# A change to a kernel

A Trainium2 kernel in Tile for eight cores. Each change is traced through the code before it is run; then its result is given, and at the end why.

## The inputs

From the reference program:

~~~python
kernel_name = 'mk_prb_d1_jaxref_r4_aa847f'
_drawn_inputs = setup_float32
def setup_float32(seed: int=0):
    np.random.seed(seed)
    _w = jnp.asarray
    def _L0_attn_setup():
        import jax, jax.numpy as jnp
        import numpy as np
        import math
        THETA = 500.0
        SCALE = 1.0
        NUM_HEADS = 16
        def apply_rope(t, theta=THETA, scale=SCALE):
            D = t.shape[-1]
            L = t.shape[-2]
            half = D // 2
            freqs = 1.0 / theta ** (jnp.arange(half, dtype=jnp.float32) / half)
            angles = scale * jnp.arange(L, dtype=jnp.float32)[:, None] * freqs[None, :]
            cos = jnp.cos(angles)
            sin = jnp.sin(angles)
            t1, t2 = (t[..., :half], t[..., half:])
            return jnp.concatenate([t1 * cos - t2 * sin, t1 * sin + t2 * cos], axis=-1)
        key = jax.random.key(0)
        k1, k2, k3 = jax.random.split(key, 3)
        B, L, Dm = (2, 1024, 256)
        x = jax.random.normal(k1, (B, L, Dm), dtype=jnp.float32)
        w_qkv = jax.random.normal(k2, (Dm, 3 * Dm), dtype=jnp.float32) * (1.0 / math.sqrt(Dm))
        b_qkv = jnp.zeros((3 * Dm,), dtype=jnp.float32)
        w_out = jax.random.normal(k3, (Dm, Dm), dtype=jnp.float32) * (1.0 / math.sqrt(Dm))
        b_out = jnp.zeros((Dm,), dtype=jnp.float32)
        return {'x': x, 'w_qkv': w_qkv, 'b_qkv': b_qkv, 'w_out': w_out, 'b_out': b_out}
    _L0_attn_in = _L0_attn_setup()
    def _L0_ffn_setup():
        import jax, jax.numpy as jnp
        import numpy as np
        B, S, D, T = (4, 1024, 256, 8)
        key = jax.random.key(0)
        k1, k2, k3, k4 = jax.random.split(key, 4)
        x = jax.random.normal(k1, (B, S, D), dtype=jnp.float32)
        tile_sigs = jax.random.normal(k2, (T, D), dtype=jnp.float32)
        bound = 1.0 / np.sqrt(D)
        W = jax.random.uniform(k3, (T, D, D), minval=-bound, maxval=bound, dtype=jnp.float32)
        b = jax.random.uniform(k4, (T, D), minval=-bound, maxval=bound, dtype=jnp.float32)
        return {'x': x, 'tile_sigs': tile_sigs, 'W': W, 'b': b}
    _L0_ffn_in = _L0_ffn_setup()
    _d = {'L0_attn_x': _L0_attn_in['x'], 'L0_attn_w_qkv': _L0_attn_in['w_qkv'], 'L0_attn_b_qkv': _L0_attn_in['b_qkv'], 'L0_attn_w_out': _L0_attn_in['w_out'], 'L0_attn_b_out': _L0_attn_in['b_out'], 'L0_ffn_tile_sigs': _L0_ffn_in['tile_sigs'], 'L0_ffn_W': _L0_ffn_in['W'], 'L0_ffn_b': _L0_ffn_in['b']}
    _x0 = _d['L0_attn_x']
    _d['L0_attn_x'] = jax.random.normal(jax.random.fold_in(jax.random.key(0), 1), (2, 2048, 256), dtype=_x0.dtype)
    del _x0
    return _d
def setup_float32(seed=0):
    import zlib
    import numpy as np
    out = dict(_drawn_inputs(seed))
    spreads = {'L0_attn_b_qkv': (0.0, 0.1), 'L0_attn_b_out': (0.0, 0.1)}
    factors = {}
    for name, (base, spread) in spreads.items():
        noise = np.random.default_rng([zlib.crc32(name.encode()), seed]).standard_normal(out[name].shape)
        drawn = base * np.exp(spread * noise) if base else spread * noise
        out[name] = jnp.asarray(drawn.astype(out[name].dtype))
    for name, factor in factors.items():
        out[name] = (out[name] * factor).astype(out[name].dtype)
    return out
def setup_inputs():
    return {k: jnp.asarray(v).astype(jnp.bfloat16) for k, v in setup_float32(0).items()}
~~~

## The kernel

This version passes the check below.

~~~python
import numpy as np
import ml_dtypes
from contextlib import ExitStack
import concourse.bass as bass
import concourse.tile as tile
from concourse import mybir
from concourse.replica_groups import get_cc_xor_peer_info
dt = mybir.dt
A = mybir.AluOpType
AF = mybir.ActivationFunctionType
BF = dt.bfloat16
F32 = dt.float32
PSUM = bass.MemoryType.PSUM
ET = mybir.EngineType
L = 2048
D = 256
H = 16
NCH = 4
QB = 256
SAFE = 57600.0
BLK = ((0, 256), (256, 128), (384, 128))
NB = len(BLK)
def input_shard_spec():
    return {"L0_attn_x": ("core_a", None, None)}
def _rope_table():
    half = 8
    freqs = (1.0 / np.float32(500.0) ** (np.arange(half, dtype=np.float32) / np.float32(half))).astype(np.float32)
    ang = (np.arange(L, dtype=np.float32)[:, None] * freqs[None, :]).astype(np.float32)
    cos, sin = np.cos(ang), np.sin(ang)
    i = np.arange(128) % 8
    blk = (np.arange(128) % 32) // 8
    tab = np.empty((NCH, 128, 512), np.float32)
    for g in range(NCH):
        tok = np.concatenate([g * 512 + 4 * np.arange(128) + j for j in range(4)])
        c, s = cos[tok].T[i], sin[tok].T[i]
        b = blk[:, None]
        tab[g] = np.where(b < 2, c, np.where(b == 2, s, -s))
    return tab.astype(ml_dtypes.bfloat16)
def _rope_sum():
    m = np.zeros((128, 128), np.float32)
    for s in range(4):
        for i in range(8):
            for ob, ibs in ((0, (0, 3)), (1, (1, 2)), (2, (1, 2)), (3, (0, 3))):
                for ib in ibs:
                    m[32 * s + 8 * ib + i, 32 * s + 8 * ob + i] = 1.0
    return m.astype(ml_dtypes.bfloat16)
def kernel(tc, ins, outs):
    nc = tc.nc
    x = ins["L0_attn_x"][0]
    wqkv = ins["L0_attn_w_qkv"]
    bqkv = ins["L0_attn_b_qkv"]
    wout = ins["L0_attn_w_out"]
    bout = ins["L0_attn_b_out"]
    sigs = ins["L0_ffn_tile_sigs"]
    W = ins["L0_ffn_W"]
    fb = ins["L0_ffn_b"]
    out = outs[0]
    tk_d = nc.inline_tensor(_rope_table(), name="ropetab")
    cm = np.zeros((128, 416), np.float32)
    cm[:, 0:128] = np.eye(128)
    cm = cm.astype(ml_dtypes.bfloat16)
    even = (np.arange(128) // 32) % 2 == 0
    cm[:, 128:256] = _rope_sum() * even
    cm[:, 256:384] = _rope_sum() * ~even
    cm[:, 384:416] = (np.arange(128)[:, None] // 32) == (np.arange(32)[None, :] % 4)
    cm_d = nc.inline_tensor(cm, name="cmats")
    im = np.zeros((128, 16), np.float32)
    im[:, 0:8] = np.arange(8)
    im[:, 8] = np.arange(128) % 32 >= 16
    im[:, 10] = 1e-5
    for h in range(4):
        im[:, 12 + h] = np.arange(128) // 32 == h
    iota_d = nc.inline_tensor(im, name="iota8")
    with ExitStack() as es:
        cp = es.enter_context(tc.tile_pool(name="const", bufs=1))
        wk = es.enter_context(tc.tile_pool(name="work", bufs=2))
        pp = es.enter_context(tc.tile_pool(name="pbuf", bufs=7))
        ps = es.enter_context(tc.tile_pool(name="ps", bufs=2, space=PSUM))
        pa = es.enter_context(tc.tile_pool(name="pa", bufs=2, space=PSUM))
        pacc = es.enter_context(tc.tile_pool(name="pacc", bufs=1, space=PSUM))
        def aux(shape=(128, 512), dtype=F32):
            return pa.tile(list(shape), dtype, name="aux", tag="aux")
        es.enter_context(tc.manual_schedule(engines={ET.PE, ET.DVE, ET.Pool, ET.Activation}))
        pid = nc.sync.partition_id()
        xs = [cp.tile([128, 4, D], BF, name=f"xs{g}") for g in range(NCH)]
        tk = [cp.tile([128, 512], BF, name=f"tk{g}") for g in range(NCH)]
        chunk = [(pid + g) % 4 for g in range(NCH)]
        def load_x(g):
            nc.sync.dma_start(out=xs[g][:], in_=x[bass.ds(chunk[g] * 512, 512), :].rearrange("(p j) d -> p j d", j=4))
        def load_tk(g):
            nc.sync.dma_start(out=tk[g][:], in_=tk_d[bass.ds(chunk[g], 1), :, :][0])
        cmt = cp.tile([128, 416], BF, name="cmt")
        ident = cmt[:, 0:128]
        rsum = [cmt[:, 128:256], cmt[:, 256:384]]
        bones = cmt[:, 384:416]
        wq_s = cp.tile([128, 2, 768], BF, name="wq_s")
        bq1 = cp.tile([1, 768], BF, name="bq1")
        im_s = cp.tile([128, 16], F32, name="im_s")
        iota = im_s[:, 0:8]
        for hx in range(2):
            nc.sync.dma_start(out=xs[0][:, 2 * hx:2 * hx + 2],
                              in_=x[bass.ds(chunk[0] * 512, 512), :].rearrange("(p j) d -> p j d", j=4)[:, 2 * hx:2 * hx + 2])
        nc.scalar.dma_start(out=wq_s[:, :, 0:512], in_=wqkv[:, 0:512].rearrange("(c p) n -> p c n", p=128))
        nc.scalar.dma_start(out=bq1[:], in_=bqkv[:].unsqueeze(0))
        nc.scalar.dma_start(out=im_s[:], in_=iota_d[:, :])
        nc.scalar.dma_start(out=cmt[:], in_=cm_d[:, :])
        load_tk(0)
        nc.sync.dma_start(out=wq_s[:, :, 512:768], in_=wqkv[:, 512:768].rearrange("(c p) n -> p c n", p=128))
        warm = cp.tile([128, 512], BF, name="warm")
        nc.vector.memset(warm[:], 1.0)
        ones = cp.tile([128, 128], BF, name="ones_s")
        nc.vector.memset(ones[:], 1.0)
        mhalf = cp.tile([128, 4], F32, name="mhalf")
        nc.gpsimd.memset(mhalf[:], -0.5)
        for g in range(1, NCH):
            load_x(g)
            load_tk(g)
        sg_s = cp.tile([8, D], BF, name="sg_s")
        nc.sync.dma_start(out=sg_s[:], in_=sigs[:, :])
        wo = cp.tile([128, 2, D], BF, name="wo")
        nc.sync.dma_start(out=wo[:], in_=wout[:, :].rearrange("(c p) n -> p c n", p=128))
        w2 = cp.tile([128, 2, 8, D], BF, name="w2")
        for c in range(2):
            nc.sync.dma_start(out=w2[:, c], in_=W[:, c * 128:(c + 1) * 128, :].rearrange("t p e -> p t e"))
        fb9 = cp.tile([128, D], BF, name="fb9")
        ohx = cp.tile([128, 4, 128], BF, name="ohx")
        ohT = cp.tile([128, 4, 128], BF, name="ohT")
        bo1 = cp.tile([1, D], BF, name="bo1")
        vt = [cp.tile([128, 4, H, 32], BF, name=f"vt{g}") for g in range(NCH)]
        kT = [cp.tile([128, 4, 512], BF, name=f"kT{g}") for g in range(NCH)]
        qzu = [cp.tile([128, 4, 512], BF, name=f"qz{u}") for u in range(2)]
        xnT = [cp.tile([128, 2, 512], BF, name=f"xnT{g}") for g in range(NCH)]
        mv0 = cp.tile([128, 4, 2], F32, name="mv0")
        bcol = cp.tile([128, 8], F32, name="bcol")
        wE = cp.tile([128, 2, 2, H, 2, 16], BF, name="wE")
        bE = cp.tile([1, 2, H, 2, 16], BF, name="bE")
        def dup_view(t, off):
            return t[:, off:off + 256].rearrange("p (h i) -> p h i", h=H).unsqueeze(2).to_broadcast([t.shape[0], H, 2, 16])
        for w in range(2):
            nc.gpsimd.tensor_copy(bE[:, w], dup_view(bq1, 256 * w))
        wEf = wE[:].rearrange("p c w h a i -> p c w (h a i)")
        bEf = bE[:].rearrange("p w h a i -> p w (h a i)")
        xnb = [cp.tile([128, 4, D], BF, name=f"xnb{g}") for g in range(NCH)]
        def ln_stats(g, js, mv):
            st = wk.tile([128, 4, 6], F32, name="st")
            for j in js:
                nc.vector.bn_stats(st[:, j], xs[g][:, j])
            for j in js:
                nc.vector.bn_aggr(mv[:, j], st[:, j])
        def ln_pool(g, js, mv):
            a, b = js[0], js[-1] + 1
            n = b - a
            ve = wk.tile([128, 4], F32, name="ve")
            nc.gpsimd.tensor_scalar(ve[:, 0:n], mv[:, a:b, 1], 1.0, 1e-5, A.mult, A.add)
            rstd = wk.tile([128, 4], F32, name="rstd")
            nc.gpsimd.tensor_tensor(rstd[:, 0:n], ve[:, 0:n], mhalf[:, 0:n], A.pow)
            nm = wk.tile([128, 4], F32, name="nm")
            nc.gpsimd.tensor_tensor(nm[:, 0:n], mv[:, a:b, 0], rstd[:, 0:n], A.mult)
            nc.gpsimd.tensor_scalar(nm[:, 0:n], nm[:, 0:n], -1.0, 0.0, A.mult, A.add)
            for i, j in enumerate(js):
                nc.gpsimd.tensor_scalar(xnb[g][:, j], xs[g][:, j], rstd[:, i:i + 1], nm[:, i:i + 1], A.mult, A.add)
        mvg = {g: cp.tile([128, 4, 2], F32, name=f"mvg{g}") for g in range(1, NCH)}
        def ln_steps(g):
            out = [lambda j=j: ln_stats(g, (j,), mvg[g]) for j in range(4)]
            out.append(lambda: (ln_pool(g, range(4), mvg[g]), vones(g)))
            return out
        def transp(dst, src, js):
            n = len(js)
            tp = aux((128, 2, n, 128), BF)
            for c in range(2):
                for i, j in enumerate(js):
                    nc.tensor.transpose(tp[:, c, i], src[:, j, c * 128:(c + 1) * 128], ident)
            nc.vector.tensor_copy(dst[:, :, js[0] * 128:(js[-1] + 1) * 128], tp[:].rearrange("p c j t -> p c (j t)"))
        def proj_k(g, c, t0=0, t1=512):
            kp = aux((128, t1 - t0))
            for dc in range(2):
                nc.tensor.matmul(kp[:], wEf[:, dc, 1, 128 * c:128 * (c + 1)], xnT[g][:, dc, t0:t1], start=dc == 0, stop=dc == 1)
            nc.vector.scalar_tensor_tensor(kT[g][:, c, t0:t1], kp[:], bcol[:, 4 + c:5 + c], tk[g][:, t0:t1], A.add, A.mult)
        qub = {}
        def proj_q(c, b):
            t0, t1 = b * QB, (b + 1) * QB
            qp = aux((128, QB))
            for dc in range(2):
                nc.tensor.matmul(qp[:], wEf[:, dc, 0, 128 * c:128 * (c + 1)], xnT[0][:, dc, t0:t1], start=dc == 0, stop=dc == 1)
            qub[c, b] = cp.tile([128, QB], BF, name=f"qu{c}_{b}")
            nc.vector.scalar_tensor_tensor(qub[c, b][:], qp[:], bcol[:, c:c + 1], tk[0][:, t0:t1], A.add, A.mult)
        def rope_q(c, b, fast=False):
            t0, t1 = b * QB, (b + 1) * QB
            q2 = aux((128, 2, QB))
            for u in range(2):
                nc.tensor.matmul(q2[:, u], rsum[u], qub[c, b][:], start=True, stop=True)
            if fast:
                nc.vector.tensor_copy(qzu[0][:, c, t0:t1], q2[:, 0])
                nc.scalar.copy(qzu[1][:, c, t0:t1], q2[:, 1])
            else:
                for u in range(2):
                    nc.vector.tensor_copy(qzu[u][:, c, t0:t1], q2[:, u])
        def proj_v(g, jp):
            vp = aux((128, 2, 256))
            for jj in range(2):
                j = 2 * jp + jj
                for dc in range(2):
                    nc.tensor.matmul(vp[:, jj], xnT[g][:, dc, j * 128:(j + 1) * 128], wq_s[:, dc, 512:768], start=dc == 0, stop=dc == 1)
            nc.vector.tensor_copy(vt[g][:, 2 * jp:2 * jp + 2, :, 0:16], vp[:].rearrange("p j (h i) -> p j h i", h=H))
        def vones(g):
            nc.gpsimd.memset(vt[g][:, :, :, 16:32], 1.0)
        def bias_cols():
            bp = aux((128, 8))
            for w in range(2):
                for c in range(4):
                    nc.tensor.matmul(bp[:, 4 * w + c:4 * w + c + 1], bEf[:, w, 128 * c:128 * (c + 1)], ones[0:1, 0:1], start=True, stop=True)
            return bp
        base = cp.tile([128, 4, D], F32, name="base")
        oh = cp.tile([128, 4, 8], F32, name="oh")
        sT = cp.tile([128, 2, 8], BF, name="sT")
        xT = cp.tile([128, 2, 512], BF, name="xT")
        nmean = cp.tile([128, 4], F32, name="nmean")
        ssum = cp.tile([128, 8], F32, name="ssum")
        sgn = cp.tile([8, D], BF, name="sgn")
        sgl = cp.tile([8, D], BF, name="sgl")
        def ffn_init():
            nc.gpsimd.memset(fb9[:], 0.0)
            nc.gpsimd.memset(ohx[:], 0.0)
            nc.gpsimd.memset(ohx[:, :, 0:1], 1.0)
            nc.sync.dma_start(out=fb9[1:9, :], in_=fb[:, :])
            nc.sync.dma_start(out=bo1[:], in_=bout[:].unsqueeze(0))
            nc.vector.tensor_scalar(sgn[:], sg_s[:], 0.0, None, A.is_gt)
            nc.vector.tensor_scalar(sgl[:], sg_s[:], 0.0, None, A.is_lt)
            nc.vector.tensor_tensor(sgn[:], sgn[:], sgl[:], A.subtract)
        def ffn_sign():
            sp = aux((128, 2, 8), BF)
            for c in range(2):
                nc.tensor.transpose(sp[:, c], sgn[:, c * 128:(c + 1) * 128], ident[0:8, 0:8])
            nc.vector.tensor_copy(sT[:], sp[:])
        scr = cp.tile([128, 4, 8], F32, name="scr")
        m8 = cp.tile([128, 4, 8], F32, name="m8")
        i8 = cp.tile([128, 4, 8], dt.uint32, name="i8")
        fi = cp.tile([128, 4], F32, name="fi")
        def route_a():
            rp = aux((128, 5, 8))
            for c in range(2):
                nc.tensor.matmul(rp[:, 4], ones[:], sT[:, c], start=c == 0, stop=c == 1)
            for j in range(4):
                for c in range(2):
                    nc.tensor.matmul(rp[:, j], xT[:, c, j * 128:(j + 1) * 128], sT[:, c], start=c == 0, stop=c == 1)
            nc.vector.tensor_copy(ssum[:], rp[:, 4])
            nc.vector.tensor_scalar(nmean[:], mv0[:, :, 0], -1.0, None, A.mult)
            for j in range(4):
                nc.vector.scalar_tensor_tensor(scr[:, j], ssum[:], nmean[:, j:j + 1], rp[:, j], A.mult, A.add)
        def route_b():
            for j in range(4):
                nc.vector.max_with_indices(m8[:, j], i8[:, j], scr[:, j])
        def route_c():
            nc.vector.tensor_copy(fi[:], i8[:, :, 0])
            for j in range(4):
                nc.vector.tensor_scalar(oh[:, j], iota, fi[:, j:j + 1], None, A.is_equal)
            nc.vector.tensor_copy(ohx[:, :, 1:9], oh[:])
        def ffn_oht():
            op = aux((128, 4, 128), BF)
            for j in range(4):
                nc.tensor.transpose(op[:, j], ohx[:, j], ident)
            nc.vector.tensor_copy(ohT[:], op[:])
        def ffn_part(j, q):
            yp = aux((128, 2, 256))
            for dc in range(2):
                nc.tensor.matmul(yp[:], xnT[0][:, dc, j * 128:(j + 1) * 128], w2[:, dc, 2 * q:2 * q + 2], start=dc == 0, stop=dc == 1)
            for u in range(2):
                t = 2 * q + u
                prev = xs[0][:, j] if t == 0 else base[:, j]
                nc.vector.scalar_tensor_tensor(base[:, j], yp[:, u], oh[:, j, t:t + 1], prev, A.mult, A.add)
        bvc = cp.tile([128, 2], BF, name="bvc")
        def out_bias_a():
            bvp = aux((128, 2))
            for c in range(2):
                nc.tensor.matmul(bvp[:, c:c + 1], bq1[:, 512 + 128 * c:640 + 128 * c], ones[0:1, 0:1], start=True, stop=True)
            nc.vector.tensor_copy(bvc[:], bvp[:])
        def out_bias_b():
            bop = aux((1, 256))
            for c in range(2):
                nc.tensor.matmul(bop[:], bvc[:, c:c + 1], wo[:, c], start=c == 0, stop=c == 1)
            nc.vector.tensor_tensor(fb9[0:1, :], bop[:], bo1[:], A.add)
        def tiles_of(qn, jp):
            return (2 * jp, 2 * jp + 1) if qn == 256 else (0, 1, 2, 3)
        def attn_unit(b, g, c, jp, sp):
            q0, qn = BLK[b]
            sc = ps.tile([128, 1024], F32, name="slot", tag="slot")
            for t, j in enumerate(tiles_of(qn, jp)):
                for r in range(2):
                    nc.tensor.matmul(
                        sc[:, r * 512 + t * qn:r * 512 + (t + 1) * qn],
                        kT[g][64 * r:64 * r + 64, c, j * 128:(j + 1) * 128],
                        qzu[sp][64 * r:64 * r + 64, c, q0:q0 + qn],
                        start=True, stop=True, tile_position=(64 * r, 0))
            p = pp.tile([128, 1024], BF, name="pexp")
            nc.scalar.activation(p[:], sc[:], AF.Exp, scale=0.25)
            return p
        def attn_pv(acc, p2, b, g, c, jp):
            qn = BLK[b][1]
            for t, j in enumerate(tiles_of(qn, jp)):
                for s in range(4):
                    u = s // 2
                    nc.tensor.matmul(
                        acc[32 * s:32 * s + 32, c * qn:(c + 1) * qn],
                        vt[g][:, j, 4 * c + s],
                        p2[s % 2][:, u * 512 + t * qn:u * 512 + (t + 1) * qn],
                        start=(g == 0 and j == 0 and c * qn % 512 == 0),
                        stop=(g == NCH - 1 and j == 3),
                        tile_position=(0, 32 * s), skip_group_check=True)
        oN = {}
        aSb = {}
        def grab(acc, b, c):
            qn = BLK[b][1]
            aSb[b, c] = cp.tile([128, qn], BF, name=f"aS{b}_{c}")
            nc.vector.tensor_copy(aSb[b, c][:], acc[:, c * qn:(c + 1) * qn])
        def norm_c(b, *cs):
            nh = BLK[b][1] // 128
            n = len(cs)
            tp = aux((128, n, nh, 128), BF)
            for i, c in enumerate(cs):
                for h in range(nh):
                    nc.tensor.transpose(tp[:, i, h], aSb[b, c][:, h * 128:(h + 1) * 128], ident)
            rl = wk.tile([128, n, nh, 4], F32, name="rl")
            if cs[0] == 0:
                oN[b] = cp.tile([128, nh, 4, 4, 16], BF, name=f"oN{b}")
            tv = tp[:].rearrange("p n h (s e) -> p (n h s) e", s=4)
            rv_ = rl[:].rearrange("p n h s -> p (n h s)")
            nc.vector.reciprocal(rv_, tv[:, :, 16])
            for i, c in enumerate(cs):
                nc.vector.tensor_tensor(oN[b][:, :, c], tp[:, i].rearrange("p h (s e) -> p h s e", s=4)[:, :, :, 0:16],
                                        rl[:, i].unsqueeze(3).to_broadcast([128, nh, 4, 16]), A.mult)
        oT = {}
        def back_t(b, *ccs):
            nh = BLK[b][1] // 128
            n = len(ccs)
            tp = aux((128, n, nh, 128), BF)
            for i, cc in enumerate(ccs):
                for h in range(nh):
                    nc.tensor.transpose(tp[:, i, h], oN[b][:, h, 2 * cc:2 * cc + 2].rearrange("p c s i -> p (c s i)"), ident)
            if ccs[0] == 0:
                oT[b] = cp.tile([128, 2, nh, 128], BF, name=f"oT{b}")
            nc.vector.tensor_tensor(oT[b][:, ccs[0]:ccs[-1] + 1], tp[:], fbT[b][:, ccs[0]:ccs[-1] + 1], A.add)
        res = [cp.tile([128, qn // 128, D], BF, name=f"res{b}") for b, (q0, qn) in enumerate(BLK)]
        recv = [cp.tile([128, 8, qn // 128 * D], BF, name=f"recv{b}") for b, (q0, qn) in enumerate(BLK)]
        ov = out.rearrange("b l d -> (b l) d").rearrange("(r p j) d -> p r j d", r=8, j=4)
        opt = {}
        def out_pre(b, last=False):
            t0, nh = BLK[b][0] // 128, BLK[b][1] // 128
            if last:
                o2 = ps.tile([128, 1024], F32, name="slot", tag="slot")
                opt[b] = [o2[:, 0:256]]
            else:
                o2 = aux((128, nh, 256))
                opt[b] = [o2[:, t] for t in range(nh)]
            for t in range(nh):
                nc.tensor.matmul(opt[b][t], ohT[:, t0 + t], fb9[:], start=True, stop=False)
                nc.tensor.matmul(opt[b][t], oT[b][:, 0, t], wo[:, 0], start=False, stop=False)
                if not last:
                    nc.tensor.matmul(opt[b][t], oT[b][:, 1, t], wo[:, 1], start=False, stop=True)
        def out_fin(b, last=False):
            t0, nh = BLK[b][0] // 128, BLK[b][1] // 128
            if last:
                nc.tensor.matmul(opt[b][0], oT[b][:, 1, 0], wo[:, 1], start=False, stop=True)
            for t in range(nh):
                nc.vector.tensor_tensor(res[b][:, t], opt[b][t], base[:, t0 + t], A.add)
        fbT = [cp.tile([128, 2, qn // 128, 128], BF, name=f"fbT{b}") for b, (q0, qn) in enumerate(BLK)]
        sq = [cp.tile([128, 4, 512], BF, name=f"sq{g}") for g in range(NCH + 1)]
        nrm = cp.tile([128, NCH + 1], F32, name="nrm")
        kmx = cp.tile([128, 1], F32, name="kmx")
        okc = cp.tile([128, 1], BF, name="okc")
        cnt = cp.tile([1, 1], dt.int32, name="cnt")
        def square_k(g):
            for c in range(4):
                nc.gpsimd.tensor_tensor(sq[g][:, c], kT[g][:, c], kT[g][:, c], A.mult)
        def square_q(b):
            for c in range(4):
                nc.gpsimd.tensor_tensor(sq[NCH][:, c, b * QB:(b + 1) * QB], qub[c, b][:], qub[c, b][:], A.mult)
        def bound(i):
            bp = aux()
            for c in range(4):
                nc.tensor.matmul(bp[32 * c:32 * c + 32, :], bones, sq[i][:, c], start=True, stop=True,
                                 tile_position=(0, 32 * c), skip_group_check=True)
            nc.vector.reduce_max(nrm[:, i:i + 1], bp[:], axis=mybir.AxisListType.X)
        def bound_ok():
            nc.vector.reduce_max(kmx[:], nrm[:, 0:NCH], axis=mybir.AxisListType.X)
            nc.vector.tensor_scalar(okc[:], nrm[:, NCH:NCH + 1], kmx[:], SAFE, A.mult, A.is_le)
        def bound_count():
            fp = aux((1, 1))
            nc.tensor.matmul(fp[:], okc[:], ones[:, 0:1], start=True, stop=True)
            nc.vector.tensor_copy(cnt[:], fp[:])
        def true_max_path(live_p, live_acc):
            fbN = cp.tile([128, 4, 16, 16], BF, name="fbN")
            ks = cp.tile([128, 4, 512], BF, name="ks")
            vs = cp.tile([128, 16, 32], BF, name="vs")
            qs = cp.tile([128, 128], BF, name="qs")
            pT = cp.tile([128, 16, 128], BF, name="pT")
            m2 = cp.tile([128, 4], F32, name="m2")
            with tc.For_i(0, 4) as c:
                with tc.For_i(0, 4) as hs:
                    with tc.For_i(0, 4) as i:
                        for g in range(NCH):
                            nc.scalar.copy(ks[:, g], kT[g][:, bass.ds(c, 1), :][:, 0])
                            nc.vector.tensor_copy(vs[:, 4 * g:4 * g + 4], vt[g][:, :, bass.ds(c * 4 + hs, 1), :][:, :, 0])
                        nc.vector.tensor_tensor(qs[:], qzu[0][:, bass.ds(c, 1), bass.ds(i * 128, 128)][:, 0],
                                                qzu[1][:, bass.ds(c, 1), bass.ds(i * 128, 128)][:, 0], A.add)
                        nc.vector.tensor_scalar(qs[:], qs[:], im_s[:, bass.ds(hs + 12, 1)], None, A.mult)
                        sl = [ps.tile([128, 1024], F32, name="slot", tag="slot") for _ in range(2)]
                        for g in range(NCH):
                            nc.tensor.matmul(sl[g // 2][:, (g % 2) * 512:(g % 2 + 1) * 512], qs[:], ks[:, g], start=True, stop=True)
                        for k in range(2):
                            nc.vector.reduce_max(m2[:, k:k + 1], sl[k][:], axis=mybir.AxisListType.X)
                        nc.vector.reduce_max(m2[:, 2:3], m2[:, 0:2], axis=mybir.AxisListType.X)
                        nc.vector.tensor_scalar(m2[:, 3:4], m2[:, 2:3], -0.25, None, A.mult)
                        for k in range(2):
                            pe = wk.tile([128, 8, 128], BF, name="pe")
                            nc.scalar.activation(pe[:].rearrange("p k t -> p (k t)"), sl[k][:], AF.Exp, bias=m2[:, 3:4], scale=0.25)
                            tp = aux((128, 8, 128), BF)
                            for t in range(8):
                                nc.tensor.transpose(tp[:, t], pe[:, t], ident)
                            nc.vector.tensor_copy(pT[:, 8 * k:8 * k + 8], tp[:])
                        ov_ = aux((128, 32))
                        for t in range(16):
                            nc.tensor.matmul(ov_[:], pT[:, t], vs[:, t], start=t == 0, stop=t == 15)
                        rl = wk.tile([128, 1], F32, name="rlf")
                        nc.vector.reciprocal(rl[:], ov_[:, 16:17])
                        nc.vector.tensor_scalar(fbN[:, bass.ds(i, 1), bass.ds(c * 4 + hs, 1), :][:, 0, 0], ov_[:, 0:16], rl[:], None, A.mult)
            for b, (q0, qn) in enumerate(BLK):
                nh = qn // 128
                tp = aux((128, 2, nh, 128), BF)
                for cc in range(2):
                    for h in range(nh):
                        nc.tensor.transpose(tp[:, cc, h], fbN[:, q0 // 128 + h, 8 * cc:8 * cc + 8].rearrange("p a i -> p (a i)"), ident)
                nc.vector.tensor_copy(fbT[b][:], tp[:])
            for u in range(2):
                nc.vector.memset(qzu[u][:], 0.0)
            for c in range(4):
                nc.vector.tensor_scalar(aSb[0, c][:], warm[:, 0:256], im_s[:, 8:9], None, A.mult)
            for g in range(NCH):
                nc.vector.memset(vt[g][:, :, :, 0:16], 0.0)
            for p in live_p:
                nc.vector.memset(p[:], 1.0)
            nc.vector.tensor_scalar(live_acc, warm[:], im_s[:, 8:9], None, A.mult)
        def send(b):
            t0, nh = BLK[b][0] // 128, BLK[b][1] // 128
            with tc.collective(replica_groups=[list(range(8))], shared_outs=[recv[b][:]], sems=1, stream=f"s{b}") as cc:
                for arm in tc.SwitchCoreId([ET.Pool, ET.SP]):
                    rank = arm.logical % 8
                    node = arm.node_id_4
                    if rank:
                        peer = get_cc_xor_peer_info(arm.logical, rank, node_id_4=node)
                        cc.remote_dma(recv[b][:, rank], res[b][:].rearrange("p t d -> p (t d)"), remote_sem=cc.sems[0],
                                      pid=peer.peer_pid, routing_id=peer.peer_routing_id, dma_engine_mask=peer.peer_dma_mask)
                    else:
                        cc.wait_entry_barrier(synchronizes=[])
                        nc.sync.dma_start(out=ov[:, 0, t0:t0 + nh, :], in_=res[b][:])
                        tot = 0
                        for r in range(1, 8):
                            tot += bin(get_cc_xor_peer_info(arm.logical + r, r, node_id_4=node).peer_dma_mask).count("1")
                        cc.wait_inc(cc.sems[0], tot, acquire=[recv[b][:]])
                        nc.sync.dma_start(out=ov[:, 1:8, t0:t0 + nh, :],
                                          in_=recv[b][:, 1:8].rearrange("p r (t d) -> p r t d", t=nh))
        wslot = ps.tile([128, 1024], F32, name="slot", tag="slot")
        def warm_up(n):
            for _ in range(n):
                nc.tensor.matmul(wslot[:, 0:512], warm[:, 0:128], warm[:], start=True, stop=True)
        sd2 = wk.tile([128, 4], F32, name="sd2")
        nc.scalar.activation(sd2[:, 0:1], warm[:, 0:1], AF.Sqrt)
        warm_up(8)
        bcp = bias_cols()
        warm_up(4)
        for dc in range(2):
            nc.vector.tensor_copy(wE[:, dc, 0], dup_view(wq_s[:, dc], 0))
            nc.scalar.copy(wE[:, dc, 1], dup_view(wq_s[:, dc], 256))
        ln_stats(0, (0, 1), mv0)
        sd = wk.tile([128, 4], F32, name="sd")
        rs0 = wk.tile([128, 4], F32, name="rs0")
        nc.scalar.activation(sd[:, 0:2], mv0[:, 0:2, 1], AF.Sqrt, bias=im_s[:, 10:11])
        ln_stats(0, (2,), mv0)
        def scale0(js):
            for j in js:
                nc.vector.tensor_scalar(xnb[0][:, j], xs[0][:, j], mv0[:, j, 0:1], rs0[:, j:j + 1], A.subtract, A.mult)
        def norm0(js):
            nc.vector.reciprocal(rs0[:, js[0]:js[-1] + 1], sd[:, js[0]:js[-1] + 1])
            scale0(js)
        norm0((0, 1))
        nc.vector.tensor_copy(bcol[:], bcp[:])
        ln_stats(0, (3,), mv0)
        nc.scalar.activation(sd[:, 2:4], mv0[:, 2:4, 1], AF.Sqrt, bias=im_s[:, 10:11])
        nc.scalar.activation(sd2[:, 2:3], warm[:, 0:1], AF.Exp)
        transp(xnT[0], xnb[0], (0, 1))
        warm_up(2)
        nc.vector.reciprocal(rs0[:, 2:4], sd[:, 2:4])
        scale0((2,))
        proj_q(0, 0)
        proj_k(0, 0, 0, 256)
        warm_up(1)
        scale0((3,))
        rope_q(0, 0, True)
        transp(xnT[0], xnb[0], (2, 3))
        vones(0)
        doubles = [(b, g, c, jp) for b in range(NB) for g in range(NCH) for c in range(4) for jp in range(BLK[b][1] // 128)]
        pend = []
        acc = {}
        def acc_of(b):
            if b == 0:
                if 0 not in acc:
                    acc[0] = pacc.tile([128, 1024], F32, name="acc")
                return acc[0]
            if 1 not in acc:
                acc[1] = pacc.tile([128, 1024], F32, name="acc")
            return acc[1][:, 512 * (b - 1):512 * b]
        def retire(item):
            p2, dd = item
            b, g, c, jp = dd
            attn_pv(acc_of(b), p2, *dd)
            if g == NCH - 1 and tiles_of(BLK[b][1], jp)[-1] == 3:
                return lambda: grab(acc_of(b), b, c)
            return None
        units = [(n, sp) for n in range(len(doubles)) for sp in range(2)]
        sched = {}
        def at(u, *fs):
            sched.setdefault(u, []).extend(fs)
        bn = ln_steps(1)
        at(1, lambda: proj_k(0, 0, 256, 512), lambda: proj_q(1, 0))
        at(2, lambda: proj_k(0, 1, 0, 256), lambda: rope_q(1, 0))
        at(3, lambda: proj_v(0, 0))
        at(4, lambda: proj_k(0, 1, 256, 512))
        at(5, lambda: proj_q(2, 0), lambda: proj_v(0, 1))
        at(6, lambda: proj_k(0, 2), bn[0])
        at(7, lambda: rope_q(2, 0), bn[1])
        at(8, lambda: proj_q(3, 0), bn[2])
        at(9, lambda: proj_k(0, 3), bn[3], bn[4])
        at(10, lambda: rope_q(3, 0))
        for g, us in ((2, (12, 14, 16, 18, 18)), (3, (26, 28, 30, 32, 32))):
            for u, f in zip(us, ln_steps(g)):
                at(u, f)
        for g, us in ((1, (13, 14, 15, 21, 25, 17, 19)), (2, (23, 27, 33, 37, 41, 31, 35)), (3, (39, 43, 47, 51, 53, 45, 49))):
            at(us[0], lambda g=g: transp(xnT[g], xnb[g], range(4)))
            for c in range(4):
                at(us[1 + c], lambda g=g, c=c: proj_k(g, c))
            for jp in range(2):
                at(us[5 + jp], lambda g=g, jp=jp: proj_v(g, jp))
        at(20, ffn_init)
        at(29, lambda: transp(xT, xs[0], range(4)))
        at(32, ffn_sign)
        at(34, route_a)
        at(38, route_b)
        at(40, route_c)
        at(42, ffn_oht)
        at(55, lambda: proj_q(0, 1))
        for cn in range(4):
            at(57 + 2 * cn, lambda c=cn: rope_q(c, 1), (lambda c=cn: proj_q(c + 1, 1)) if cn < 3 else out_bias_a)
        at(64, out_bias_b)
        at(68, bound_count)
        def ffn_at(j, us):
            for q, u in enumerate(us):
                at(u, lambda q=q: ffn_part(j, q))
        ffn_at(0, (65, 67, 69, 75))
        at(77, lambda: norm_c(0, 0, 1))
        at(79, lambda: norm_c(0, 2, 3))
        at(81, lambda: back_t(0, 0, 1))
        ffn_at(1, (83, 85, 87, 89))
        at(91, lambda: out_pre(0))
        at(93, lambda: (out_fin(0), send(0)))
        ffn_at(2, (95, 97, 99, 101))
        at(103, lambda: norm_c(1, 0, 1))
        at(105, lambda: norm_c(1, 2, 3))
        at(107, lambda: back_t(1, 0, 1))
        at(109, lambda: out_pre(1))
        at(111, lambda: (out_fin(1), send(1)))
        ffn_at(3, (113, 115, 117, 119))
        at(125, lambda: norm_c(2, 0))
        at(127, lambda: norm_c(2, 1))
        at(19, lambda: square_k(0))
        at(33, lambda: square_k(1))
        at(42, lambda: square_k(2))
        at(43, lambda: square_q(0))
        at(54, lambda: square_k(3))
        at(61, lambda: square_q(1))
        at(36, lambda: bound(0))
        at(44, lambda: bound(1))
        at(54, lambda: bound(2))
        at(64, lambda: bound(3))
        at(66, lambda: bound(4), bound_ok)
        at(0, lambda: [nc.gpsimd.memset(t[:], 0.0) for t in fbT])
        def keep_warm():
            wp = aux()
            nc.tensor.matmul(wp[:], warm[:, 0:128], warm[:], start=True, stop=True)
        cur = None
        for un, (n, sp) in enumerate(units):
            dd = doubles[n]
            b, g, c, jp = dd
            p = attn_unit(b, g, c, jp, sp)
            fin = None
            if sp == 0:
                cur = p
                if len(pend) > 1:
                    fin = retire(pend.pop(0))
            else:
                pend.append(((cur, p), dd))
            if fin:
                fin()
            for f in sched.get(un, ()):
                f()
            if sp == 1 and un not in sched and un - 1 not in sched:
                keep_warm()
            if un == 73:
                rv = nc.values_load(cnt[0:1, 0:1], min_val=0, max_val=128)
                with tc.If(rv < 128, preferred_fallthrough_block=False):
                    true_max_path([t for pr, _ in pend for t in pr], acc_of(1))
        retire(pend.pop(0))()
        back_t(2, 0)
        out_pre(2, True)
        norm_c(2, 2)
        retire(pend.pop(0))()
        norm_c(2, 3)
        back_t(2, 1)
        out_fin(2, True)
        send(2)
~~~

## The check

Each version is built for the chip and then run in the instruction-level simulator with its race detector on. The run must end, and the outputs must be finite and agree with the reference within bounds. A version can fail by a data race, a semaphore race, a deadlock, NaN or inf, wrong values, a read of memory that it has not written, or a refusal by the build. The simulator fills memory that was never written with NaN and refuses most reads of bytes that still belong to an earlier tile. Tile gives a tile its slot at its first write; tiles of one tag take their slots in the order in which the code first writes them, while other ready work may be reordered; a deadlock over slots is found when the kernel is built. The race detector takes semaphore waits and drains, with what follows from them, as order. Queue order serves between TensorE's matmuls and transposes, except in the row-tile case below; on another engine it does not order a compute instruction's write after an earlier compute instruction's read, whatever the distance. It also counts as data races, when nothing orders them, two engines on one PSUM bank and 32-partition quadrant, reads included; two matmuls from different row tiles of one tiling mode into one bank and quadrant; and two Pool instructions in which different Q7 cores both read or both write the same 16 partitions, the cores being counted from each operand's start partition. A wait on an engine's compute instruction covers its earlier compute instructions. Most reads of SBUF or PSUM bytes last written under another tensor's name are refused, padding included.

## Change 1, to the kernel above

~~~diff
--- before.py
+++ after.py
@@ -74,7 +74,7 @@
     with ExitStack() as es:
         cp = es.enter_context(tc.tile_pool(name="const", bufs=1))
         wk = es.enter_context(tc.tile_pool(name="work", bufs=2))
-        pp = es.enter_context(tc.tile_pool(name="pbuf", bufs=7))
+        pp = es.enter_context(tc.tile_pool(name="pbuf", bufs=13))
         ps = es.enter_context(tc.tile_pool(name="ps", bufs=2, space=PSUM))
         pa = es.enter_context(tc.tile_pool(name="pa", bufs=2, space=PSUM))
         pacc = es.enter_context(tc.tile_pool(name="pacc", bufs=1, space=PSUM))
@@ -522,18 +522,18 @@
         bn = ln_steps(1)
         at(1, lambda: proj_k(0, 0, 256, 512), lambda: proj_q(1, 0))
         at(2, lambda: proj_k(0, 1, 0, 256), lambda: rope_q(1, 0))
-        at(3, lambda: proj_v(0, 0))
-        at(4, lambda: proj_k(0, 1, 256, 512))
-        at(5, lambda: proj_q(2, 0), lambda: proj_v(0, 1))
-        at(6, lambda: proj_k(0, 2), bn[0])
-        at(7, lambda: rope_q(2, 0), bn[1])
-        at(8, lambda: proj_q(3, 0), bn[2])
-        at(9, lambda: proj_k(0, 3), bn[3], bn[4])
-        at(10, lambda: rope_q(3, 0))
+        at(3, lambda: proj_k(0, 1, 256, 512))
+        at(4, lambda: proj_q(2, 0))
+        at(5, lambda: proj_k(0, 2))
+        at(6, lambda: rope_q(2, 0), bn[0])
+        at(7, lambda: proj_q(3, 0), lambda: proj_v(0, 0), bn[1])
+        at(9, lambda: proj_k(0, 3), bn[2])
+        at(10, lambda: rope_q(3, 0), bn[3], bn[4])
+        at(11, lambda: proj_v(0, 1))
         for g, us in ((2, (12, 14, 16, 18, 18)), (3, (26, 28, 30, 32, 32))):
             for u, f in zip(us, ln_steps(g)):
                 at(u, f)
-        for g, us in ((1, (13, 14, 15, 21, 25, 17, 19)), (2, (23, 27, 33, 37, 41, 31, 35)), (3, (39, 43, 47, 51, 53, 45, 49))):
+        for g, us in ((1, (13, 15, 17, 21, 25, 18, 19)), (2, (23, 27, 33, 37, 41, 31, 35)), (3, (39, 43, 47, 51, 53, 45, 49))):
             at(us[0], lambda g=g: transp(xnT[g], xnb[g], range(4)))
             for c in range(4):
                 at(us[1 + c], lambda g=g, c=c: proj_k(g, c))
@@ -593,15 +593,17 @@
             fin = None
             if sp == 0:
                 cur = p
-                if len(pend) > 1:
+                if len(pend) > (4 if un < 71 else 3 if un < 72 else 2 if un < 93 else 1):
                     fin = retire(pend.pop(0))
             else:
                 pend.append(((cur, p), dd))
+                if un in (71, 73, 93):
+                    fin = retire(pend.pop(0))
             if fin:
                 fin()
             for f in sched.get(un, ()):
                 f()
-            if sp == 1 and un not in sched and un - 1 not in sched:
+            if sp == 1 and un not in sched and un - 1 not in sched and un not in (71, 73, 93):
                 keep_warm()
             if un == 73:
                 rv = nc.values_load(cnt[0:1, 0:1], min_val=0, max_val=128)
~~~

### Trace

1. The diff, in order.
- `pp` goes from 7 to 13 buffers: SBUF, tag `pexp`, [128, 1024] BF, 2048 bytes each.
- Units 3 to 11 are re-dealt: `proj_v(0, 0)` moves from 3 to 7, `proj_v(0, 1)` from 5 to 11. `proj_k`, `proj_q` and `rope_q` of chunk 0 shift by up to one unit, and `bn[0..4]` move to 6, 7, 9, 10, 10.
- Chunk 1: `proj_k(1, 0)` and `proj_k(1, 1)` move to 15 and 17, `proj_v(1, 0)` to 18; 13, 21, 25 and 19 stay.
- The threshold on `pend` becomes 4, 3, 2 or 1 by unit, an extra retire comes at 71, 73 and 93, and `keep_warm` is barred there.

2. Does SBUF hold 12288 more bytes per partition?
- `xs`, `tk`, `cmt`, `wq_s`, `bq1`, `im_s`, `warm`, `ones`, `mhalf`: about 19088. `sg_s`, `wo`, `w2`, `fb9`, `ohx`, `ohT`, `bo1` bring 31888.
- `vt` 16384, `kT` 16384, `qzu` 8192, `xnT` 8192: 81040. `wE`, `bE`, `xnb` and small columns: about 95500.
- `qub` 4096, `base` 4096, `xT` 2048, signs and routing: about 107500. `aSb` 4096, `oN`, `oT`, `res` and `fbT` 2048 each: about 119800.
- `recv` 16384, `sq` 20480: about 156600. The fallback's `fbN`, `ks`, `vs`, `qs`, `pT`: about 168200. `work`, with `pe` at 2 × 2048: about 173500.
- `pbuf` 13 × 2048 = 26624 gives about 200000. The Trainium skill's SBUF page gives about 208 KiB usable, or 212992. The margin is near 13 KB, so the space suffices.

3. Are the K and Q operands written before the scores that read them? Double n runs in units 2n and 2n+1, and a unit's scheduled work follows its scores.
- n=1 (unit 2) reads `kT[0]` c=0, tokens 256 to 511: unit 1.
- n=2 (unit 4), c=1: `proj_k(0, 1, 0, 256)` and `rope_q(1, 0)` at 2, after `proj_q(1, 0)` at 1. n=3 (unit 6): the second half is at 3.
- n=4 (unit 8), c=2: `proj_q` 4, `proj_k` 5, `rope_q` 6.
- n=6 (unit 12), c=3: `proj_q` 7, `proj_k` 9, `rope_q` 10.
- Chunk 1: n=8 (unit 16) has `proj_k(1, 0)` at 15; n=10 (20) has 17; n=12 (24) has 21; n=14 (28) has 25. `transp` at 13 reads `xnb[1]`, whose `ln_pool` is `bn[4]` at 10, after `bn[3]` in the same list.
- `square_k(0)` at 19 and `square_k(1)` at 33 still follow their last `proj_k`, at 9 and 25. Every reader has its writer before it in the code.

4. Could a PV product read `vt` before it is filled? The condition is `len(pend) > 4` on even units. After unit 9 `pend` holds n=0 to 4, so unit 10 retires n=0, and in general unit 2n+10 retires n.
- n=0 (unit 10) reads tiles 0 and 1: `proj_v(0, 0)` at 7. n=1 (unit 12) reads tiles 2 and 3: `proj_v(0, 1)` at 11. `vones(0)` precedes the loop.
- n=8 (unit 26): chunk 1 at 18 and 19, ones at 10. n=16 (42): 31 and 35. n=24 (58): 45 and 49. All closed.

5. Can thirteen `pexp` buffers lock up? At unit 10 the eleventh tile is written with ten in `pend`; n=0 is then retired. Unit 11 writes the twelfth, unit 12 the thirteenth. Unit 13 writes the fourteenth, which needs the buffer of n=0's first tile, freed by products issued at unit 10. Steadily eleven tiles at most are unretired. Each wait points to earlier code, and PE, DVE, Pool and Activation keep the written order, so no cycle forms. The deeper queue adds no `slot` tile: a score slot is freed by its Exp, not by the PV product.

6. Changeover from block 0 (n=0 to 31) to block 1 (n=32 to 47).
- Unit 70 retires n=30, leaving 4. Unit 71 appends n=35 and retires n=31, leaving n=32 to 35.
- At unit 72 neither `un < 71` nor `un < 72` holds, so the threshold is 2; 4 exceeds it and n=32 goes. Unit 73 appends n=36 and retires n=33; n=34, 35, 36 remain.
- The grabs of block 0 come with n=25, 27, 29, 31 at units 60, 64, 68, 71. `acc` has one buffer; its second tile is first written by n=32 at 72, after the last grab is issued at 71 through `if fin: fin()`. Its release waits on DVE work earlier in the code: no loss and no deadlock.

7. Does the conditional at 73 still see existing tiles? `aSb[0, 3]` is made at 71, so all four `aSb[0, c]` exist. `acc_of(1)` was created at 72. `pend` gives six live `pexp` tiles, all written, and no `cur` is outstanding after an odd unit. In the fallback, `live_acc` covers all 512 columns of the bank; n=34 and 35 (c=2, 3) find their written bits clear after the start of n=32, as the Trainium skill's PSUM page describes, and overwrite with zero values and positive denominators. That stays finite. The arm is unlikely anyway: q and k have 16 roughly unit-variance entries per head, so squared norms multiply to a few thousand against `SAFE` of 57600.

8. The remaining handovers.
- Unit 74 retires n=34, then n at 2n+6; unit 92 retires n=43. Unit 93 appends n=46 and retires n=44; unit 94 (threshold 1) n=45, unit 96 n=46, unit 98 n=47. From 94 on this equals the earlier pace, and n=62 and 63 are left for the two tail retires.
- Grabs for block 1 fall at 93, 94, 96 and 98, before `norm_c(1, 0, 1)` at 103. `norm_c(0, 2, 3)` at 79 follows the grabs at 68 and 71.
- Where a grab on DVE and the next PV on PE share a bank, both are Tile accesses to one tensor and are serialised by bank.

9. Start flags: `start` depends on g, j and c alone, and retires stay in order of n, so the first product into each bank and column tile is still the one with `start`. The sums and rounding do not change. New `aux` users keep written order; each tile's DVE copy follows its matmuls.

10. Weighing: no fault was followed to a failure. The riskiest new access is the first write of the second `acc` tile at unit 72, closed by the retire of n=31 and its grab at 71; next is `proj_v(0, 1)` at 11 ahead of n=1 at 12. The forecast is that the version passes.

Verdict before the run: it passes the check (chance of passing: 92 in 100).

### Result

The version passed the check.

## Why change 1 passed

A near version read memory that it had not written, or went out of bounds:

~~~text
concourse.bass_interp.WorkerFailure: Worker process crashed during simulation: 1 (exit code 1), 2 (exit code 1), 3 (exit code 1), 4 (exit code 1), 5 (exit code 1), 6 (exit code 1), 7 (exit code 1), 8 (exit code 1)
Worker 1 raised RuntimeError: Attempt to read data for sbuf tensor vt0_159 (id: 28) accessed memory that's partially uninitialized
(The other workers' errors are in this exception's `raised`, and on stderr.)
~~~

From that version to this one:

~~~diff
--- before.py
+++ after.py
@@ -75,5 +75,5 @@
         cp = es.enter_context(tc.tile_pool(name="const", bufs=1))
         wk = es.enter_context(tc.tile_pool(name="work", bufs=2))
-        pp = es.enter_context(tc.tile_pool(name="pbuf", bufs=11))
+        pp = es.enter_context(tc.tile_pool(name="pbuf", bufs=13))
         ps = es.enter_context(tc.tile_pool(name="ps", bufs=2, space=PSUM))
         pa = es.enter_context(tc.tile_pool(name="pa", bufs=2, space=PSUM))
@@ -594,9 +594,9 @@
             if sp == 0:
                 cur = p
-                if len(pend) > (3 if un < 71 else 1):
+                if len(pend) > (4 if un < 71 else 3 if un < 72 else 2 if un < 93 else 1):
                     fin = retire(pend.pop(0))
             else:
                 pend.append(((cur, p), dd))
-                if un in (71, 73):
+                if un in (71, 73, 93):
                     fin = retire(pend.pop(0))
             if fin:
@@ -604,5 +604,5 @@
             for f in sched.get(un, ()):
                 f()
-            if sp == 1 and un not in sched and un - 1 not in sched and un not in (71, 73):
+            if sp == 1 and un not in sched and un - 1 not in sched and un not in (71, 73, 93):
                 keep_warm()
             if un == 73:
~~~

The place that decides between the two versions is the first PV product on tiles 2 and 3 of chunk 0. The change moves `proj_v(0, 1)` to unit 11 (`at(11, lambda: proj_v(0, 1))`), and `retire` in a unit runs before that unit's scheduled work.

With `len(pend) > (4 if un < 71 ...`, `pend` first holds five pairs after unit 9. Unit 10 then retires n=0 (tiles 0 and 1, filled at unit 7) and unit 12 retires n=1 (tiles 2 and 3, filled at unit 11).

The near version has `len(pend) > (3 if un < 71 else 1)`. There `pend` holds four pairs after unit 7, so n=0 goes at unit 8 and n=1 at unit 10, one unit ahead of `proj_v(0, 1)`. `vones(0)` has written only columns 16 to 31 of each head, so the product reads a half-written tile. The message, "sbuf tensor vt0_159 ... partially uninitialized", fits; it names no instruction, but n=1 is the only product that the near version's code places ahead of the `proj_v` that fills its tiles.

The deciding rule is from the check: memory must be written before it is read. Tile makes a read depend on a write only if that write stands earlier in the code.

The later thresholds and the retires at 71, 73 and 93 drain the deeper queue, so n=31 is grabbed at unit 71, before the conditional at unit 73 names `aSb[0, c]`. That n=31 is grabbed before n=32 first writes the next `acc` follows from the order of `pend` and from `fin()` in the same unit, whatever the thresholds.

On a chip. No chip run of this version is shown, and a pass in the simulator leaves that open.

The trace in hindsight. The forecast was right. Step 4 decided it: "`proj_v(0, 1)` at 11" before n=1 at unit 12. Step 10 ranked the `acc` handover first and this margin of one unit second; the near run shows that this one is easily lost.

Two details are false. Step 1 says "`bn[0..4]` move to 6, 7, 9, 10, 10": `bn[0]` and `bn[1]` were already at 6 and 7, so only three move. Step 9 says "`start` depends on g, j and c alone": the line tests `c * qn % 512 == 0`, so the block width counts too; with 256 columns c=0 and c=2 start, with 128 only c=0. The finding stands.

The pass settles space, slots and the `acc` handover. Step 7's view that the fallback is unlikely is a guess; no run shown says whether that arm ran.

To carry over. When consumers are delayed so that producers can move later, count for the first trips in which unit each consumer comes out of the queue, and check that its producer stands in an earlier unit: here a depth of 4 just suffices and 3 does not.
